# A change to a kernel

A Trainium2 kernel in raw Bass for eight cores. Each change is traced through the code before it is run; then its result is given, and at the end why.

## The inputs

From the reference program:

~~~python
kernel_name = 'mk_prb_d1_jaxref_1024_d9d627'
~~~

The reference program's inputs, by name, type and shape, before any split over the cores:

~~~text
L0_attn_x: float32 [16, 2048, 1024]
L0_attn_Wqkv: float32 [1024, 3072]
L0_attn_bqkv: float32 [3072]
L0_attn_Wproj: float32 [1024, 1024]
L0_attn_bproj: float32 [1024]
L0_attn_mapping: int32 [4096]
L0_ffn_w_gate: float32 [2816, 1024]
L0_ffn_w_up: float32 [2816, 1024]
L0_ffn_w_down: float32 [1024, 2816]
~~~

## The kernel

This version passes the check below. Parts that the changes do not touch are left out, as marked.

~~~python
import numpy as np
import ml_dtypes
import concourse.bass as bass
import concourse.mybir as mybir
from concourse.bass_utils import run_bass_kernel_spmd
from concourse.bass_core_rust import IndirectOffsetOnAxis
from contextlib import ExitStack
F32 = mybir.dt.float32
BF16 = mybir.dt.bfloat16
FP16 = mybir.dt.float16
I32 = mybir.dt.int32
U16 = mybir.dt.uint16
# ... lines 13 to 16 left out
SEQ = 2048
D = 1024
NT = SEQ // 128
NSEQ = 2
NTT = NSEQ * NT
H = 16
HP = H // 2
I3 = 3072
FI = 2816
NKC = D // 128
NIC = FI // 128
SCALE = 0.125
NSEG = 8
# ... lines 30 to 36 left out
GRID = 1.5 * 2.0 ** 32
VW = H * 65
PVG = 18
# ... lines 40 to 46 stand in the diff
CHUNKS = []
for _r in range(NKC):
    for _c0, _cw in ((0, 1024), (1024, 1024), (2048, 768)):
        CHUNKS.append(("d", _r, _c0, _cw))
for _r in range(NIC):
    CHUNKS.append(("g", _r, 0, 1024))
# ... lines 53 to 68 stand in the diff
    order += [("v", 0, kt, oc) for kt in range(4) for oc in range(2)]
    for j in range(NTT + 2):
        if j >= 2:
            order += [("p", j - 2, oc) for oc in range(2)]
        pair = j // 2 + 1
        if pair < NT:
            order += [("q", pair, 2 * (j % 2) + i) for i in range(2)]
# ... lines 76 to 85 stand in the diff
FILL = fill_order()
TURN = turn_order()
class Sem:
# ... lines 89 to 91 left out
    def inc(self, inst, n=1):
        inst.then_inc(self.h, n)
        self.v += n
        return self.v
def build_nc():
    nc = bass.Bass("TRN2", target_bir_lowering=False)
    xin = nc.dram_tensor("xin", [NSEQ * SEQ, D], F32, kind="ExternalInput").ap()
    Wqkv = nc.dram_tensor("Wqkv", [D, I3], F32, kind="ExternalInput").ap()
    Wproj = nc.dram_tensor("Wproj", [D, D], F32, kind="ExternalInput").ap()
    bvp = nc.dram_tensor("bvp", [2, D], F32, kind="ExternalInput").ap()
# ... lines 102 to 104 left out
    mrow = nc.dram_tensor("mrow", [2, D], I32, kind="ExternalInput").ap()
    wg = nc.dram_tensor("wg", [FI, D], F32, kind="ExternalInput").ap()
    wu = nc.dram_tensor("wu", [FI, D], F32, kind="ExternalInput").ap()
    wd = nc.dram_tensor("wd", [D, FI], F32, kind="ExternalInput").ap()
# ... lines 109 to 112 left out
    out = nc.dram_tensor("out", [NSEQ * SEQ, D], F32, kind="ExternalOutput").ap()
    partial_dram = nc.dram_tensor("partial_dram", [NSEQ * SEQ, D], F32, kind="Internal").ap()
    wdq_dram = nc.dram_tensor("wdq_dram", [D, FI], BF16, kind="Internal").ap()
    kd = [nc.dram_tensor(f"kd{s}", [(NSEG + 1) * 128, 512], BF16, kind="Internal").ap() for s in range(NSEQ)]
    vd = [nc.dram_tensor(f"vd{s}", [(NSEG + 1) * 64, VW], BF16, kind="Internal").ap() for s in range(NSEQ)]
# ... lines 118 to 120 left out
    O_D = O_W1 + 45056
    O_Q = O_D + 45056
    O_P = O_Q + 16384
    O_R = O_P + 16384
    O_END = 229344
    class Region:
        def __init__(self, start, end):
            self.at, self.end = start, end
        def place(self, name, shape, dt):
            n = 1
            for d in shape[1:]:
                n *= d
            n *= {F32: 4, I32: 4, BF16: 2, FP16: 2, U16: 2, I16: 2}[dt]
            o = self.at
            self.at += (n + 31) // 32 * 32
            assert self.at <= self.end, (name, self.at, self.end)
            return nc.alloc_sbuf_tensor_at(name, shape, dt, offset=o)
    r0 = Region(O_W0, O_W1)
    wgT = [r0.place("wgT0", [128, NKC, HU], BF16)]
    wuT = [r0.place("wuT0", [128, NKC, HU], BF16)]
    r1 = Region(O_W1, O_D)
    wgT.append(r1.place("wgT1", [128, NKC, HU], BF16))
# ... lines 143 to 149 stand in the diff
    iota = rz.place("iota", [128, 2], F32)
    mix = rz.place("mix", [128, 20], I32)
    sgi = rz.place("sgi", [1, 32], I32)
    sgb = rz.place("sgb", [1, 32], BF16)
    rk = Region(O_W1, O_D)
    Wk_sb = rk.place("Wk_sb", [128, NKC, D], BF16)
    Wv_sb = rk.place("Wv_sb", [128, NKC, D], BF16)
    xnTk = [None, rk.place("xnTk1", [128, NKC, 512], BF16)]
    vst = [rk.place(f"vst{i}", [128, HP, 65], BF16) for i in range(3)]
    ra = Region(O_D, O_Q)
    QT = [ra.place(f"QT{i}", [128, NKC, 256], BF16) for i in range(2)]
    Kb = [ra.place(f"Kb{i}", [128, 2, 512], BF16) for i in range(2)]
    Vb = [ra.place(f"Vb{i}", [128, VW], BF16) for i in range(3)]
    ssub = ra.place("ssub", [128, 1024], F32)
# ... lines 164 to 176 stand in the diff
    xn = [rr.place(f"xn{i}", [128, D], BF16) for i in range(2)]
    wrow = [rr.place(f"wrow{i}", [128, D], F32) for i in range(3)]
    wki = rr.place("wki", [128, D], I16)
    wc = [rr.place(f"wc{i}", [128, D], U16) for i in range(2)]
    rows = rr.place("rows", [128, D], BF16)
# ... lines 182 to 184 left out
    xidx = rr.place("xidx", [128, 40], I32)
# ... lines 186 to 192 left out
    FREE = rr.at
# ... lines 194 to 200 left out
    rx = Region(O_R, O_R + 4096)
    xqT = [rx.place(f"xqT{i}", [128, NKC, 128], BF16) for i in range(2)]
    rx = Region(O_R + 8192, O_R + 20480)
    xb = [rx.place(f"xb{i}", [128, D], F32) for i in range(2)]
    xc = [rx.place(f"xc{i}", [128, D], U16) for i in range(2)]
    rq, rp = Region(O_Q, O_P), Region(O_P, O_R)
    sg = [rq.place("sg0", [128, HU], F32), rp.place("sg1", [128, HU], F32)]
    su = [rq.place("su0", [128, HU], F32), rp.place("su1", [128, HU], F32)]
    xki = rq.place("xki", [128, D], I16)
    hki = rp.place("hki", [128, HU], I16)
    rh = Region(O_R + 4096, O_R + 8192)
# ... lines 212 to 214 left out
    rb = Region(O_R + 20480, O_END)
    pp = [rb.place(f"pp{i}", [128, D], F32) for i in range(2)]
    hc = [rb.place(f"hc{i}", [128, HU], U16) for i in range(2)]
    hqT = [rb.place(f"hqT{i}", [128, HB, 128], BF16) for i in range(3)]
    assert rb.at <= FREE
    with ExitStack() as st:
        psb = lambda n, s, d: st.enter_context(nc.psum_tensor(n, s, d))
        mksem = lambda n: Sem(st.enter_context(nc.semaphore(n)))
# ... lines 223 to 225 left out
        acc = [psb(f"acc{i}", [128, 512], F32) for i in range(2)]
        psG = [psS[:, 0:512], psS[:, 512:1024], psT[:].bitcast(F32)]
        psV = [psPV[:, 512 * i:512 * (i + 1)] for i in range(3)]
        psD = [acc[0][:], acc[1][:]]
        blocks = lambda ap: ap.rearrange("p (g s) -> p g s", s=16)
        spread = lambda ap, nb: ap.rearrange("p g -> p g ()").broadcast_to((128, nb, 16))
        h64 = lambda ap: ap.rearrange("p (g d) -> p g d", d=64)
        ld_ix, ld_sg, ld_c, ld_mr = mksem("ld_ix"), mksem("ld_sg"), mksem("ld_c"), mksem("ld_mr")
        ld_row, ld_wk, ld_wv, ld_wq, ld_wp = [mksem("ld_" + n) for n in ("row", "wk", "wv", "wq", "wp")]
# ... lines 235 to 246 stand in the diff
        v_ld = [mksem(f"v_ld{i}") for i in range(3)]
        s_pe, s_max, s_sub, s_exp = [mksem("s_" + n) for n in ("pe", "max", "sub", "exp")]
        pv_pe, pv_eps, pv_rcp, pv_ev = [mksem("pv_" + n) for n in ("pe", "eps", "rcp", "ev")]
        w_ld = [mksem(f"w_ld{i}") for i in range(3)]
        w_am, w_sc, w_rc, w_v, w_k, w_vh, w_rnd, w_out = [
            mksem("w_" + n) for n in ("am", "sc", "rc", "v", "k", "vh", "rnd", "out")]
        w_tr = [mksem(f"w_tr{i}") for i in range(2)]
        wd_tr = mksem("wd_tr")
        xld = [mksem(f"xld{i}") for i in range(2)]
        pld = [mksem(f"pld{i}") for i in range(2)]
        padd = [mksem(f"padd{i}") for i in range(2)]
        ost = [mksem(f"ost{i}") for i in range(2)]
        xqt = [mksem(f"xqt{i}") for i in range(2)]
        hqt = [mksem(f"hqt{i}") for i in range(3)]
        gate_done, up_done, down_u = mksem("gate_done"), mksem("up_done"), mksem("down_u")
        silu_ev, copy_ev, h_k, h_vh = mksem("silu_ev"), mksem("copy_ev"), mksem("h_k"), mksem("h_vh")
        x_bn, x_ag, x_e, x_p, x_rs, x_n = [mksem("x_" + n) for n in ("bn", "ag", "e", "p", "rs", "n")]
        x_am, x_sc, x_rc, x_v, x_k, x_vh, x_rnd, x_out = [
            mksem("x_" + n) for n in ("am", "sc", "rc", "v", "k", "vh", "rnd", "out")]
        h_mul, h_am, h_sc, h_rc, h_v, h_rnd, h_out = [
            mksem("h_" + n) for n in ("mul", "am", "sc", "rc", "v", "rnd", "out")]
        resid = mksem("resid")
        NU = 2 * NTT
# ... lines 270 to 282 stand in the diff
                        if c >= 3:
                            sync.wait_ge(w_k.h, c - 2)
                        w_ld[c % 3].inc(sync.dma_start(
                            out=wrow[c % 3][:, 0:cw],
                            in_=src[128 * r:128 * (r + 1), c0:c0 + cw]), 16)
                    if c >= 2:
# ... lines 289 to 293 left out
                                out=wdq_dram[128 * r:128 * (r + 1), c0:c0 + cw],
                                in_=wc[b % 2][:, 0:cw].bitcast(BF16)), 16)
# ... lines 296 to 308 stand in the diff
                    if c in (NCH - 6, NCH - 4):
                        t = (c - (NCH - 6)) // 2
                        sync.wait_ge(ln_ap.h, len(NORM))
                        xld[t].inc(sync.dma_start(out=xb[t][:], in_=xin[128 * t:128 * (t + 1), :]), 16)
                for t in range(2):
                    sync.wait_ge(x_out.h, t + 1)
                    if t == 0:
                        sync.wait_ge(fill_pe.h, FILL[("q", NT - 2, 3)] + 1)
                    xqt[t].inc(sync.dma_start_transpose(out=xqT[t][:], in_=xc[t][:].bitcast(BF16)), 16)
                    sync.wait_ge(x_k.h, t + 1)
                    xld[t].inc(sync.dma_start(out=xb[t][:], in_=xin[128 * (t + 2):128 * (t + 3), :]), 16)
                sync.wait_ge(w_tr[0].h, moved(NWD - 2))
                sync.wait_ge(w_tr[1].h, moved(NWD - 1))
                sync.wait_ge(fill_ev.h, FILL[("p", NTT - 1, 1)] + 1)
# ... lines 323 to 332 left out
                for s in range(0, NU + 5):
                    if s % 2 == 1:
                        t = (s + 5) // 2
                        if 4 <= t < NTT:
                            sync.wait_ge(x_k.h, t - 1)
                            xld[t % 2].inc(sync.dma_start(out=xb[t % 2][:], in_=xin[128 * t:128 * (t + 1), :]), 16)
# ... lines 339 to 364 left out
            def _(pool):
                def gather_x(e):
# ... lines 367 to 391 stand in the diff
                def norm_scale(e):
                    n = NORM[e]
                    mv, o = lnst[n % 2], lnr[n % 2]
                    pool.wait_ge(ln_ag.h, n + 1)
                    if n >= 2:
                        pool.wait_ge(ln_ap.h, n - 1)
                    ln_e.inc(pool.tensor_scalar(o[:, 2:3], mv[:, 13:14], 1e-5, None, ALU.add))
                    pool.wait_ge(ln_e.h, n + 1)
                    ln_p.inc(pool.tensor_tensor(o[:, 0:1], o[:, 2:3], mhalf[:], ALU.pow))
                    pool.wait_ge(ln_p.h, n + 1)
                    ln_rs.inc(pool.tensor_scalar(o[:, 1:2], mv[:, 12:13], o[:, 0:1], -1.0, ALU.mult, ALU.mult))
                def x_scale(t):
# ... lines 404 to 407 left out
                    x_e.inc(pool.tensor_scalar(o[:, 2:3], mv[:, 13:14], 1e-5, None, ALU.add))
                    pool.wait_ge(x_e.h, t + 1)
# ... lines 410 to 470 stand in the diff
                        x_scale(1)
                for s in range(0, NU):
# ... lines 473 to 477 left out
                    if s % 2 == 1:
                        pool.wait_ge(pld[r % 2].h, 16 * (r // 2 + 1))
                        padd[r % 2].inc(pool.dma_start(out=pp[r % 2][:], in_=xin[128 * r:128 * (r + 1), :],
                                                       accum_op=ALU.add), 16)
            @blk.tensor
            def _(pe):
                def turn_x(e):
                    n, t = TURN[e], NORM[e]
                    pe.wait_ge(ln_ap.h, t + 1)
                    if n >= 1:
                        pe.wait_ge(turn_ev.h, n)
                    m = None
                    for c in range(NKC):
                        m = pe.transpose(psT[:, 128 * c:128 * (c + 1)], xn[t % 2][:, 128 * c:128 * (c + 1)], ident[:])
                    assert turn_pe.v == n
                    turn_pe.inc(m)
# ... lines 494 to 502 left out
                def bank(n):
                    if n >= 2:
                        pe.wait_ge(fill_ev.h, n - 1)
                    assert fill_pe.v == n, (fill_pe.v, n)
                    return acc[n % 2]
                def keys(seq, hp):
                    if seq == 0 and hp == 0:
                        pe.wait_ge(ld_wk.h, 16 * NKC)
                    if hp == 0:
                        pe.wait_ge(turn_ev.h, TURN[("k", 4 * seq + 3)] + 1)
                    a = bank(FILL[("kt", seq, hp)])
                    m = None
                    for k in range(NKC):
                        m = pe.matmul(a[:], Wk_sb[:, k, 128 * hp:128 * (hp + 1)], xnTk[seq][:, k, :],
                                      start=(k == 0), stop=(k == NKC - 1))
                    fill_pe.inc(m)
                def values(seq, kt, oc):
                    if seq == 0 and kt == 0 and oc == 0:
                        pe.wait_ge(ld_wv.h, 16 * NKC)
                        pe.wait_ge(ld_row.h, 16)
                        pe.wait_ge(mk_ok.h, 1)
                    a = bank(FILL[("v", seq, kt, oc)])
                    pe.matmul(a[:], sel[:, 256:384], rows[:, 512 * oc:512 * (oc + 1)], start=True, stop=False)
                    m = None
                    for k in range(NKC):
                        m = pe.matmul(a[:], xnTk[seq][:, k, 128 * kt:128 * (kt + 1)],
                                      Wv_sb[:, k, 512 * oc:512 * (oc + 1)], start=False, stop=(k == NKC - 1))
                    fill_pe.inc(m)
                def queries(pair, f):
                    if pair == 0 and f == 0:
                        pe.wait_ge(ld_wq.h, 16 * NKC)
# ... lines 534 to 543 left out
                def scores(j):
                    b, pair = j % 2, j // 2
                    pe.wait_ge(k_ld[b].h, 32 * (j // 2 + 1))
                    pe.wait_ge(fill_ev.h, FILL[("q", pair, 3)] + 1)
# ... lines 548 to 553 left out
                    mask = rows[:, 64 * (j % NT):64 * (j % NT) + 64].rearrange("p q -> p () q").broadcast_to((128, HP, 64))
                    for par in range(2):
                        pe.matmul(h64(psS[:, 512 * par:512 * (par + 1)]), sel[:, 0:128], mask, start=True, stop=False)
                    m = None
                    for hp in range(HP):
                        for half in range(2):
                            for par in range(2):
                                m = pe.matmul(
                                    psS[64 * half:64 * half + 64, 512 * par + 64 * hp:512 * par + 64 * hp + 64],
                                    Kb[b][64 * par:64 * par + 64, half, 64 * hp:64 * hp + 64],
                                    QT[pair % 2][64 * par:64 * par + 64, hp, 128 * b + 64 * half:128 * b + 64 * half + 64],
                                    start=False, stop=(hp == HP - 1))
                    s_pe.inc(m)
                def weigh(j):
# ... lines 568 to 581 left out
                    pv_pe.inc(m)
                def project(j, oc):
                    if j == 0 and oc == 0:
                        pe.wait_ge(ld_wp.h, 16 * NKC)
                    if oc == 0:
                        pe.wait_ge(turn_ev.h, TURN[("a", j)] + 1)
                    a = bank(FILL[("p", j, oc)])
                    pe.matmul(a[:], sel[:, 128:256], rows[:, 512 * oc:512 * (oc + 1)], start=True, stop=False)
                    m = None
                    for c in range(NKC):
                        m = pe.matmul(a[:], atT[j % 2][:, c, :], Wp_sb[:, c, 512 * oc:512 * (oc + 1)],
                                      start=False, stop=(c == NKC - 1))
                    fill_pe.inc(m)
                pe.wait_ge(ld_c.h, 80)
                pe.wait_ge(sg_ok.h, 1)
# ... lines 597 to 622 stand in the diff
                    pair = j // 2 + 1
                    if pair < NT:
                        queries(pair, 2 * (j % 2))
                        queries(pair, 2 * (j % 2) + 1)
                    for e in more_fills(j):
                        if e[0] == "kt":
                            keys(e[1], e[2])
                        else:
                            values(e[1], e[2], e[3])
                    if j >= 1:
                        turn_a(j - 1)
                for s in range(NU + 3):
                    if s < NU:
# ... lines 636 to 644 left out
                        for c, (i0, iw) in enumerate(UCH):
# ... lines 646 to 648 left out
                            elif g == 0:
                                pe.wait_ge(s_sub.h, NTT)
                            elif g == 2:
# ... lines 652 to 660 left out
                            elif g == 0:
# ... lines 662 to 671 left out
                    if u >= 0:
# ... lines 673 to 676 left out
                        if u == 0:
                            pe.wait_ge(wd_tr.h, 16 * NKC)
                            pe.wait_ge(fill_ev.h, len(FILL))
                        m = None
                        for oc in range(2):
                            for k in range(HB):
                                m = pe.matmul(psD[oc], hqT[u % 3][:, k, :],
                                              wdT[:, HB * half + k, 512 * oc:512 * (oc + 1)],
# ... lines 685 to 687 left out
            def _(act):
                def quant(c):
                    cw = CHUNKS[c][3]
                    act.wait_ge(w_v.h, c + 1)
                    w_k.inc(act.activation(wki[:, 0:cw], wrow[c % 3][:, 0:cw], AF.Copy, scale=QS14, bias=-0.5))
                    act.wait_ge(w_k.h, c + 1)
                    if c >= 2:
                        act.wait_ge(w_tr[c % 2].h, moved(c - 2))
                    w_vh.inc(act.activation(wc[c % 2][:, 0:cw].bitcast(FP16), wki[:, 0:cw], AF.Copy,
                                            scale=C_MUL, bias=C_ADD))
                def apply(e):
                    n = NORM[e]
                    act.wait_ge(ln_rs.h, n + 1)
                    if n >= 2:
                        act.wait_ge(turn_pe.h, TURN[NORMED[n - 2]] + 1)
                    ln_ap.inc(act.activation(xn[n % 2][:], raw_x(e)[:], AF.Identity,
                                             bias=lnr[n % 2][:, 1:2], scale=lnr[n % 2][:, 0:1]))
                def untwist_x(e):
                    n, t = TURN[e], e[1]
                    if e[0] == "k":
                        dst = xnTk[t // 4][:, :, 128 * (t % 4):128 * (t % 4 + 1)]
                    else:
                        dst = xnT[(t // 2) % 2][:, :, 128 * (t % 2):128 * (t % 2 + 1)]
                        if t >= 4:
                            act.wait_ge(fill_pe.h, FILL[("q", t // 2 - 2, 3)] + 1)
                    act.wait_ge(turn_pe.h, n + 1)
                    assert turn_ev.v == n
                    turn_ev.inc(act.copy(dst, psT[:].rearrange("p (c t) -> p c t", t=128)))
                def untwist_a(j):
                    n = TURN[("a", j)]
                    act.wait_ge(turn_pe.h, n + 1)
                    if j >= 2:
                        act.wait_ge(fill_pe.h, FILL[("p", j - 2, 1)] + 1)
                    assert turn_ev.v == n
                    turn_ev.inc(act.copy(atT[j % 2][:], psT[:].rearrange("p (c t) -> p c t", t=128)))
                def key_out(seq, hp):
# ... lines 724 to 749 stand in the diff
                    if f == 0 and pair >= 2:
                        act.wait_ge(s_pe.h, 2 * (pair - 1))
                    assert fill_ev.v == n
                    act.activation(QT[pair % 2][:, 2 * f, :], acc[n % 2][:, 0:256], AF.Identity,
                                   bias=bq_sb[:, 2 * f:2 * f + 1], scale=1.0)
                    fill_ev.inc(act.activation(QT[pair % 2][:, 2 * f + 1, :], acc[n % 2][:, 256:512], AF.Identity,
                                               bias=bq_sb[:, 2 * f + 1:2 * f + 2], scale=1.0))
                def exponent(j):
                    act.wait_ge(s_sub.h, j + 1)
                    if j >= 2:
                        act.wait_ge(pv_pe.h, j - 1)
                    s_exp.inc(act.activation(sexp[j % 2][:], ssub[:], AF.Exp, scale=SCALE))
                def project_out(j):
                    for oc in range(2):
                        n = FILL[("p", j, oc)]
                        act.wait_ge(fill_pe.h, n + 1)
                        if j >= 2 and oc == 0:
                            act.wait_ge(p_st[j % 2].h, 16 * (j // 2))
                        assert fill_ev.v == n
                        fill_ev.inc(act.copy(po[j % 2][:, 512 * oc:512 * (oc + 1)], acc[n % 2][:]))
                    act.wait_ge(fill_ev.h, FILL[("p", j, 1)] + 1)
# ... lines 771 to 787 left out
                ld_c.inc(act.dma_start(out=onesr[:], in_=ones_in[:, :]), 16)
                ld_c.inc(act.dma_start(out=iota[:], in_=iota_in[:, :]), 16)
# ... lines 790 to 860 stand in the diff
                        quant(now[0])
                    pair = j // 2 + 1
                    if pair < NT:
                        query_out(pair, 2 * (j % 2))
                        query_out(pair, 2 * (j % 2) + 1)
                    for e in more_fills(j):
                        if e[0] == "kt":
                            key_out(e[1], e[2])
# ... lines 869 to 881 left out
                for s in range(0, NU + 2):
# ... lines 883 to 891 left out
                    if hq_now:
# ... lines 893 to 895 left out
                        elif u == 0:
# ... lines 897 to 901 left out
                    if s < NU:
                        for c, (i0, iw) in enumerate(UCH):
# ... lines 904 to 917 left out
            def _(dve):
# ... lines 919 to 956 left out
                def norm_stats(e):
                    n = NORM[e]
# ... lines 959 to 966 stand in the diff
                    ln_bn.inc(dve.bn_stats(st_[:, 6:12], x[:, 512:1024]))
                def norm_aggr(e):
                    n = NORM[e]
                    dve.wait_ge(ln_bn.h, 2 * (n + 1))
                    ln_ag.inc(dve.bn_aggr(lnst[n % 2][:, 12:14], lnst[n % 2][:, 0:12]))
                def score_max(j):
                    dve.wait_ge(s_pe.h, j + 1)
                    s_max.inc(dve.tensor_reduce(smax[:], h64(psS[:]), AX.X, ALU.max))
                def score_sub(j):
# ... lines 976 to 978 left out
                    s_sub.inc(dve.tensor_tensor(h64(ssub[:]), h64(psS[:]),
# ... lines 980 to 983 left out
                def weight_sum(j):
                    dve.wait_ge(pv_pe.h, j + 1)
# ... lines 986 to 1028 left out
                ix_ok.inc(dve.tensor_scalar(xidx[:, 0:20], mix[:], 2047.0, 0.0, ALU.min, ALU.add))
                ix_ok.inc(dve.tensor_scalar(xidx[:, 20:40], mix[:], 2047.0, 2048.0, ALU.min, ALU.add))
# ... lines 1031 to 1034 left out
                dve.wait_ge(sg_int.h, 1)
                sg_ok.inc(dve.tensor_scalar_min(sgb[:], sgi[:], float(NSEG)))
                dve.memset(kzero[:], 0.0)
# ... lines 1038 to 1044 stand in the diff
                dve.wait_ge(mk_f.h, 1)
                dve.wait_ge(zero_ok.h, 1)
                mk_ok.inc(dve.tensor_scalar(rows[0:2, :], mrf[:], 1.0, -8e9, ALU.min, ALU.mult))
                dve.wait_ge(sg_ps.h, 1)
                dve.wait_ge(ld_c.h, 80)
                kv_ix.inc(dve.tensor_scalar(kgi[:], psS[:, 0:32], 128.0, iota[:, 0:1], ALU.mult, ALU.add))
                sgp = psS[:, 0:32].rearrange("p (j h) -> p j h", h=2)
# ... lines 1052 to 1059 stand in the diff
                    for n in behind.get(c, []):
                        norm_stats(NORMED[n])
                        norm_aggr(NORMED[n])
                left = False
                for j in range(NTT + 1):
# ... lines 1065 to 1080 left out
                        weight_recip(j - 1)
                    if now:
# ... lines 1083 to 1094 stand in the diff
                        w_rescale(now[0])
                        w_recip(now[1])
                        w_divide(now[1])
                    if j < NTT and now and now[-1] == NCH - 1:
                        left = True
                    elif left:
# ... lines 1101 to 1118 left out
                for s in range(0, NU + 4):
                    r = (s - 5) // 2
                    if s % 2 == 1 and 0 <= r < NTT:
                        dve.wait_ge(down_u.h, 2 * (r + 1))
                        dve.wait_ge(padd[r % 2].h, 16 * (r // 2 + 1))
                        for oc in range(2):
                            resid.inc(dve.tensor_add(pp[r % 2][:, 512 * oc:512 * (oc + 1)], psD[oc],
                                                     pp[r % 2][:, 512 * oc:512 * (oc + 1)]))
# ... lines 1127 to 1176 left out
def kernel(L0_attn_x, L0_attn_Wqkv, L0_attn_bqkv, L0_attn_Wproj, L0_attn_bproj,
# ... lines 1178 to 1183 left out
    consts = dict(
        Wqkv=np.ascontiguousarray(np.asarray(L0_attn_Wqkv, np.float32)),
        bvp=np.ascontiguousarray(np.stack([bproj, bqkv[2 * D:3 * D]])),
        bqk=np.ascontiguousarray(bqkv[0:2 * D].reshape(2 * NKC, 128).T),
        Wproj=np.ascontiguousarray(np.asarray(L0_attn_Wproj, np.float32)),
# ... lines 1189 to 1208 left out
~~~

## The check

Each version is built for the chip and then run in the instruction-level simulator with its race detector on. The run must end, and the outputs must be finite and agree with the reference within bounds. A version can fail by a data race, a semaphore race, a deadlock, NaN or inf, wrong values, a read of memory that it has not written, or a refusal by the build. The simulator fills memory that was never written with NaN and refuses most reads of bytes that still belong to an earlier tile.

## Change 1, to the kernel above

~~~diff
--- before.py
+++ after.py
@@ -40,7 +40,8 @@
 NKT = 8
 def norm_order():
     order = [("k", i) for i in range(4)] + [("q", j) for j in range(4)]
-    order += [("k", i) for i in range(4, NKT)] + [("q", j) for j in range(4, NTT)]
+    order += [("q", 4), ("k", 4), ("k", 5), ("q", 5), ("k", 6), ("k", 7)]
+    order += [("q", j) for j in range(6, NTT)]
     return {e: n for n, e in enumerate(order)}
 NORM = norm_order()
 NORMED = list(NORM)
@@ -53,16 +54,23 @@
     CHUNKS.append(("u", _r, 0, 1024))
 NCH = len(CHUNKS)
 NWD = 3 * NKC
-NPRO = 13
+NPRO = 11
 CHUNK_END = [min(NCH, NPRO + ((j + 1) * (NCH - NPRO) + 30) // (NTT - 1)) for j in range(NTT)]
 def slot_chunks(j):
     return list(range(CHUNK_END[j - 1] if j else NPRO, CHUNK_END[j]))
+MORE = [("kt", 1, hp) for hp in range(HP)] + [("v", 1, kt, oc) for kt in range(4) for oc in range(2)]
 def more_fills(j):
-    if j < 4:
-        return [("kt", 1, 2 * j), ("kt", 1, 2 * j + 1)]
+    if j < 2:
+        return []
     if j < 8:
-        return [("v", 1, j - 4, 0), ("v", 1, j - 4, 1)]
-    return []
+        return MORE[2 * (j - 2):2 * (j - 2) + 2]
+    return MORE[j + 4:j + 5]
+def turned_in(j):
+    first = {0: [("q", 4), ("k", 4), ("k", 5)], 1: [("q", 5), ("k", 6), ("k", 7)]}
+    return first.get(j, [("q", j + 4)] if j + 4 < NTT else [])
+def normed_in(j):
+    first = {0: [("k", 6), ("k", 7)], 1: [("q", 6), ("q", 7)]}
+    return first.get(j, [("q", j + 6)] if j + 6 < NTT else [])
 def fill_order():
     order = [("kt", 0, hp) for hp in range(HP)]
     order += [("q", 0, f) for f in range(4)]
@@ -76,10 +84,9 @@
         order += more_fills(j)
     return {e: n for n, e in enumerate(order)}
 def turn_order():
-    order = NORMED[0:NKT + 4]
+    order = NORMED[0:8]
     for j in range(NTT + 1):
-        if j + 4 < NTT:
-            order.append(("q", j + 4))
+        order += turned_in(j)
         if j >= 1:
             order.append(("a", j - 1))
     return {e: n for n, e in enumerate(order)}
@@ -143,7 +150,7 @@
     wuT.append(r1.place("wuT1", [128, NKC, HU], BF16))
     wdT = Region(O_D, O_Q).place("wdT", [128, NIC, D], BF16)
     rz = Region(O_W0, O_W1)
-    xgk = [rz.place(f"xgk{i}", [128, D], F32) for i in range(NKT)]
+    xgk = [rz.place(f"xgk{i}", [128, D], F32) for i in range(8)]
     ktst = rz.place("ktst", [128, NSEG, HP, 64], BF16)
     kzero = rz.place("kzero", [128, 512], BF16)
     onesr = rz.place("onesr", [1, 128], BF16)
@@ -164,13 +171,14 @@
     sexp = [ra.place(f"sexp{i}", [128, 1024], BF16) for i in range(2)]
     atk = [ra.place(f"atk{i}", [128, PVG * 64], BF16) for i in range(2)]
     atT = [ra.place(f"atT{i}", [128, NKC, 128], BF16) for i in range(2)]
+    xnTk[0] = Region(ra.at, ra.at + 8192).place("xnTk0", [128, NKC, 512], BF16)
     po = [ra.place(f"po{i}", [128, D], F32) for i in range(2)]
+    vst.append(ra.place("vst3", [128, HP, 65], BF16))
     rkx = Region(O_D, O_Q)
     mri = rkx.place("mri", [2, D], I32)
     mrf = rkx.place("mrf", [2, D], F32)
     Wq_sb = Region(O_Q, O_P).place("Wq_sb", [128, NKC, D], BF16)
     Wp_sb = Region(O_P, O_R).place("Wp_sb", [128, NKC, D], BF16)
-    xnTk[0] = Region(O_P, O_R).place("xnTk0", [128, NKC, 512], BF16)
     rr = Region(O_R, O_END)
     xnT = [rr.place(f"xnT{i}", [128, NKC, 256], BF16) for i in range(2)]
     xg = [rr.place(f"xg{i}", [128, D], F32) for i in range(2)]
@@ -235,12 +243,13 @@
         ix_ok, sg_int, sg_ok, sg_ps, kv_ix = [mksem(n) for n in ("ix_ok", "sg_int", "sg_ok", "sg_ps", "kv_ix")]
         zero_ok, mk_f, mk_ok, vst_ok = [mksem(n) for n in ("zero_ok", "mk_f", "mk_ok", "vst_ok")]
         xk_ld = [mksem(f"xk_ld{i}") for i in range(NKT)]
+        xq_ld = [mksem(f"xq_ld{i}") for i in range(4)]
         xg_ld = [mksem(f"xg_ld{i}") for i in range(2)]
         ln_bn, ln_ag, ln_e, ln_p, ln_rs, ln_ap = [mksem("ln_" + n) for n in ("bn", "ag", "e", "p", "rs", "ap")]
         turn_pe, turn_ev = mksem("turn_pe"), mksem("turn_ev")
         fill_pe, fill_ev = mksem("fill_pe"), mksem("fill_ev")
-        kt_st = mksem("kt_st")
-        v_st = [mksem(f"v_st{i}") for i in range(3)]
+        kt_st = [mksem(f"kt_st{i}") for i in range(2)]
+        v_st = [mksem(f"v_st{i}") for i in range(4)]
         z_st = mksem("z_st")
         p_st = [mksem(f"p_st{i}") for i in range(2)]
         k_ld = [mksem(f"k_ld{i}") for i in range(2)]
@@ -270,13 +279,23 @@
         UCH = [(0, 512), (512, 512), (1024, 384)]
         moved = lambda c: 16 * (c // 2 + 1)
         def raw_x(e):
-            return xgk[e[1]] if e[0] == "k" else xg[e[1] % 2]
+            if e[0] == "k":
+                return xgk[e[1] % 4]
+            return xgk[4 + e[1]] if e[1] < 4 else xg[e[1] % 2]
         def value_store(seq, kt, oc):
             return 8 * seq + 2 * kt + oc
+        v_stored = lambda seq: 16 * 2 * (seq + 1)
         with nc.Block() as blk:
             @blk.sync
             def _(sync):
                 for c in range(NCH + 2):
+                    if c == 3:
+                        sync.wait_ge(vst_ok.h, 1)
+                        for seq in range(NSEQ):
+                            z_st.inc(sync.dma_start(out=kd[seq][NSEG * 128:, :], in_=kzero[:]), 16)
+                            for oc in range(2):
+                                z_st.inc(sync.dma_start(out=vd[seq][NSEG * 64:, 520 * oc:520 * (oc + 1)],
+                                                        in_=vst[0][0:64, :, :].rearrange("p h e -> p (h e)")), 16)
                     if c < NCH:
                         kind, r, c0, cw = CHUNKS[c]
                         src = {"d": wd, "g": wg, "u": wu}[kind]
@@ -296,13 +315,14 @@
                         else:
                             dst = (wgT if kind == "g" else wuT)[r // HB]
                             if b == NWD:
-                                sync.wait_ge(ln_ap.h, NKT + 4)
-                                sync.wait_ge(kt_st.h, 32)
+                                sync.wait_ge(ln_ap.h, NORM[("k", NKT - 1)] + 1)
+                                sync.wait_ge(kt_st[0].h, 32)
+                                sync.wait_ge(kt_st[1].h, 32)
                                 sync.wait_ge(z_st.h, 96)
                             if b == NWD + 2 * HB:
                                 sync.wait_ge(fill_pe.h, FILL[("v", 1, 3, 1)] + 1)
-                                for i in range(3):
-                                    sync.wait_ge(v_st[i].h, 16 * len(range(i, 16, 3)))
+                                for i in range(4):
+                                    sync.wait_ge(v_st[i].h, v_stored(1))
                             w_tr[b % 2].inc(sync.dma_start_transpose(
                                 out=dst[:, :, 128 * (r % HB):128 * (r % HB + 1)],
                                 in_=wc[b % 2][:].bitcast(BF16)), 16)
@@ -367,25 +387,30 @@
                     if e[0] == "k":
                         t = e[1]
                         col = 20 * (t // 4) + 16 + t % 4
+                        if t >= 4:
+                            pool.wait_ge(ln_ap.h, NORM[("k", t - 4)] + 1)
                         xk_ld[t].inc(pool.indirect_dma_start(
-                            xgk[t][:], None, xin[:, :], IndirectOffsetOnAxis(xidx[:, col:col + 1], 0)), 16)
+                            xgk[t % 4][:], None, xin[:, :], IndirectOffsetOnAxis(xidx[:, col:col + 1], 0)), 16)
                     else:
                         q = e[1]
                         col = 20 * (q // NT) + q % NT
-                        if q >= 2:
+                        if q >= 6:
                             pool.wait_ge(ln_ap.h, NORM[("q", q - 2)] + 1)
-                        xg_ld[q % 2].inc(pool.indirect_dma_start(
-                            xg[q % 2][:], None, xin[:, :], IndirectOffsetOnAxis(xidx[:, col:col + 1], 0)), 16)
-                def gather_kv(j):
+                        ld = xq_ld[q] if q < 4 else xg_ld[q % 2]
+                        ld.inc(pool.indirect_dma_start(
+                            raw_x(e)[:], None, xin[:, :], IndirectOffsetOnAxis(xidx[:, col:col + 1], 0)), 16)
+                def gather_k(j):
                     seq, jj = j // NT, j % NT
                     if j >= 2:
                         pool.wait_ge(s_pe.h, j - 1)
-                    if j >= 3:
-                        pool.wait_ge(pv_pe.h, j - 2)
                     for half in range(2):
                         k_ld[j % 2].inc(pool.indirect_dma_start(
                             Kb[j % 2][:, half, :], None, kd[seq][:, :],
                             IndirectOffsetOnAxis(kgi[:, 2 * jj + half:2 * jj + half + 1], 0)), 16)
+                def gather_v(j):
+                    seq, jj = j // NT, j % NT
+                    if j >= 3:
+                        pool.wait_ge(pv_pe.h, j - 2)
                     v_ld[j % 3].inc(pool.indirect_dma_start(
                         Vb[j % 3][:], None, vd[seq][:, :],
                         IndirectOffsetOnAxis(vgi[:, jj:jj + 1], 0)), 16)
@@ -410,61 +435,72 @@
                     x_p.inc(pool.tensor_tensor(o[:, 0:1], o[:, 2:3], mhalf[:], ALU.pow))
                     pool.wait_ge(x_p.h, t + 1)
                     x_rs.inc(pool.tensor_scalar(o[:, 1:2], mv[:, 12:13], o[:, 0:1], -1.0, ALU.mult, ALU.mult))
-                for c in range(NKC):
+                for c in range(4):
                     ld_wk.inc(pool.dma_start(out=Wk_sb[:, c, :], in_=Wqkv[128 * c:128 * (c + 1), D:2 * D]), 16)
                 pool.wait_ge(ix_ok.h, 2)
                 for i in range(4):
                     gather_x(("k", i))
+                for c in range(4, NKC):
+                    ld_wk.inc(pool.dma_start(out=Wk_sb[:, c, :], in_=Wqkv[128 * c:128 * (c + 1), D:2 * D]), 16)
                 gather_x(("q", 0))
                 gather_x(("q", 1))
+                for c in range(4):
+                    ld_wq.inc(pool.dma_start(out=Wq_sb[:, c, :], in_=Wqkv[128 * c:128 * (c + 1), 0:D]), 16)
+                norm_scale(("k", 0))
+                norm_scale(("k", 1))
+                for c in range(4, NKC):
+                    ld_wq.inc(pool.dma_start(out=Wq_sb[:, c, :], in_=Wqkv[128 * c:128 * (c + 1), 0:D]), 16)
+                norm_scale(("k", 2))
+                norm_scale(("k", 3))
+                gather_x(("q", 2))
+                gather_x(("q", 3))
                 pool.wait_ge(zero_ok.h, 1)
                 ld_row.inc(pool.dma_start(out=rows[2:4, :], in_=bvp[:, :]), 16)
                 for c in range(NKC):
-                    ld_wq.inc(pool.dma_start(out=Wq_sb[:, c, :], in_=Wqkv[128 * c:128 * (c + 1), 0:D]), 16)
-                norm_scale(("k", 0))
-                norm_scale(("k", 1))
-                for c in range(NKC):
                     ld_wv.inc(pool.dma_start(out=Wv_sb[:, c, :], in_=Wqkv[128 * c:128 * (c + 1), 2 * D:3 * D]), 16)
-                norm_scale(("k", 2))
-                norm_scale(("k", 3))
                 norm_scale(("q", 0))
-                gather_x(("q", 2))
                 norm_scale(("q", 1))
-                gather_x(("q", 3))
-                for i in range(4, NKT):
-                    gather_x(("k", i))
+                gather_x(("q", 4))
+                gather_x(("k", 4))
+                gather_x(("k", 5))
+                gather_x(("q", 5))
                 norm_scale(("q", 2))
                 norm_scale(("q", 3))
-                gather_x(("q", 4))
-                gather_x(("q", 5))
-                for i in range(4, NKT):
-                    norm_scale(("k", i))
-                norm_scale(("q", 4))
-                norm_scale(("q", 5))
                 pool.wait_ge(kv_ix.h, 3)
                 pool.wait_ge(z_st.h, 96)
-                pool.wait_ge(kt_st.h, 16)
-                for i in range(3):
-                    pool.wait_ge(v_st[i].h, 16 * len(range(i, 8, 3)))
-                gather_kv(0)
-                pool.wait_ge(fill_pe.h, FILL[("v", 0, 3, 1)] + 1)
-                for c in range(NKC):
+                pool.wait_ge(kt_st[0].h, 16)
+                pool.wait_ge(kt_st[1].h, 16)
+                gather_k(0)
+                gather_x(("k", 6))
+                gather_x(("k", 7))
+                for c in range(4):
+                    ld_wp.inc(pool.dma_start(out=Wp_sb[:, c, :], in_=Wproj[128 * c:128 * (c + 1), :]), 16)
+                norm_scale(("q", 4))
+                norm_scale(("k", 4))
+                for i in range(4):
+                    pool.wait_ge(v_st[i].h, v_stored(0))
+                gather_v(0)
+                for c in range(4, NKC):
                     ld_wp.inc(pool.dma_start(out=Wp_sb[:, c, :], in_=Wproj[128 * c:128 * (c + 1), :]), 16)
                 gather_x(("q", 6))
+                norm_scale(("k", 5))
+                norm_scale(("q", 5))
                 for j in range(NTT):
                     if j + 1 < NTT:
                         if j + 1 == NT:
-                            pool.wait_ge(kt_st.h, 32)
-                            for i in range(3):
-                                pool.wait_ge(v_st[i].h, 16 * len(range(i, 16, 3)))
+                            for i in range(2):
+                                pool.wait_ge(kt_st[i].h, 32)
+                            for i in range(4):
+                                pool.wait_ge(v_st[i].h, v_stored(1))
                         pool.wait_ge(s_max.h, j + 1)
+                        gather_k(j + 1)
                         if j >= 1:
                             pool.wait_ge(pv_pe.h, j)
-                        gather_kv(j + 1)
+                        gather_v(j + 1)
                     if j + 7 < NTT:
                         gather_x(("q", j + 7))
-                    if j + 6 < NTT:
-                        norm_scale(("q", j + 6))
+                    for e in normed_in(j):
+                        norm_scale(e)
                     if j == NTT - 4:
                         x_scale(0)
                     if j == NTT - 2:
@@ -597,26 +633,31 @@
                 sg_ps.inc(pe.matmul(psS[:, 0:32], onesr[0:1, :], sgb[0:1, :], start=True, stop=True))
                 for i in range(4):
                     turn_x(("k", i))
-                for hp in range(HP):
+                for hp in range(4):
                     keys(0, hp)
                 turn_x(("q", 0))
+                for hp in range(4, 6):
+                    keys(0, hp)
                 turn_x(("q", 1))
+                for hp in range(6, HP):
+                    keys(0, hp)
                 for f in range(4):
                     queries(0, f)
-                for kt in range(4):
+                turn_x(("q", 2))
+                for kt in range(2):
                     values(0, kt, 0)
                     values(0, kt, 1)
-                turn_x(("q", 2))
                 turn_x(("q", 3))
-                for i in range(4, NKT):
-                    turn_x(("k", i))
+                for kt in range(2, 4):
+                    values(0, kt, 0)
+                    values(0, kt, 1)
                 for j in range(NTT + 1):
                     if j < NTT:
                         scores(j)
                     if j >= 1:
                         weigh(j - 1)
-                    if j + 4 < NTT:
-                        turn_x(("q", j + 4))
+                    for e in turned_in(j):
+                        turn_x(e)
                     if j >= 2:
                         project(j - 2, 0)
                         project(j - 2, 1)
@@ -724,26 +765,28 @@
                     n = FILL[("kt", seq, hp)]
                     act.wait_ge(fill_pe.h, n + 1)
                     if seq == 1 and hp == 0:
-                        act.wait_ge(kt_st.h, 16)
+                        act.wait_ge(kt_st[0].h, 16)
+                        act.wait_ge(kt_st[1].h, 16)
                     assert fill_ev.v == n
                     fill_ev.inc(act.activation(ktst[:, :, hp, :], acc[n % 2][:].rearrange("p (s i) -> p s i", i=64),
                                                AF.Identity, bias=bq_sb[:, NKC + hp:NKC + hp + 1], scale=1.0))
-                    if hp == HP - 1:
+                    if hp % 4 == 3:
+                        h0 = hp - 3
                         act.wait_ge(fill_ev.h, n + 1)
-                        kt_st.inc(act.dma_start(
-                            out=kd[seq][0:NSEG * 128, :].rearrange("(s p) c -> p s c", p=128),
-                            in_=ktst[:].rearrange("p s h i -> p s (h i)")), 16)
+                        kt_st[hp // 4].inc(act.dma_start(
+                            out=kd[seq][0:NSEG * 128, 64 * h0:64 * (hp + 1)].rearrange("(s p) c -> p s c", p=128),
+                            in_=ktst[:, :, h0:hp + 1, :].rearrange("p s h i -> p s (h i)")), 16)
                 def value_out(seq, kt, oc):
                     n, i = FILL[("v", seq, kt, oc)], value_store(seq, kt, oc)
                     act.wait_ge(fill_pe.h, n + 1)
-                    if i >= 3:
-                        act.wait_ge(v_st[i % 3].h, 16 * (i // 3))
+                    if i >= 4:
+                        act.wait_ge(v_st[i % 4].h, 16 * (i // 4))
                     assert fill_ev.v == n
-                    fill_ev.inc(act.copy(vst[i % 3][:, :, 0:64], h64(acc[n % 2][:])))
+                    fill_ev.inc(act.copy(vst[i % 4][:, :, 0:64], h64(acc[n % 2][:])))
                     act.wait_ge(fill_ev.h, n + 1)
-                    v_st[i % 3].inc(act.dma_start(
+                    v_st[i % 4].inc(act.dma_start(
                         out=vd[seq][128 * kt:128 * (kt + 1), 520 * oc:520 * (oc + 1)],
-                        in_=vst[i % 3][:].rearrange("p h e -> p (h e)")), 16)
+                        in_=vst[i % 4][:].rearrange("p h e -> p (h e)")), 16)
                 def query_out(pair, f):
                     n = FILL[("q", pair, f)]
                     act.wait_ge(fill_pe.h, n + 1)
@@ -790,71 +833,67 @@
                 ld_mr.inc(act.dma_start(out=mri[:], in_=mrow[:, :]), 16)
                 ld_c.inc(act.dma_start(out=bq_sb[:], in_=bqk[:, :]), 16)
                 act.wait_ge(ld_c.h, 80)
-                for i in range(3):
-                    quant(i)
-                    apply(("k", i))
-                    untwist_x(("k", i))
+                quant(0)
+                apply(("k", 0))
+                apply(("k", 1))
+                untwist_x(("k", 0))
+                apply(("k", 2))
+                untwist_x(("k", 1))
                 apply(("k", 3))
+                untwist_x(("k", 2))
                 untwist_x(("k", 3))
-                act.wait_ge(vst_ok.h, 1)
-                for seq in range(NSEQ):
-                    z_st.inc(act.dma_start(out=kd[seq][NSEG * 128:, :], in_=kzero[:]), 16)
-                    for oc in range(2):
-                        z_st.inc(act.dma_start(out=vd[seq][NSEG * 64:, 520 * oc:520 * (oc + 1)],
-                                               in_=vst[0][0:64, :, :].rearrange("p h e -> p (h e)")), 16)
+                apply(("q", 0))
+                key_out(0, 0)
+                quant(1)
+                key_out(0, 1)
+                apply(("q", 1))
+                key_out(0, 2)
+                key_out(0, 3)
+                untwist_x(("q", 0))
+                quant(2)
+                key_out(0, 4)
+                key_out(0, 5)
+                apply(("q", 2))
+                untwist_x(("q", 1))
+                key_out(0, 6)
                 quant(3)
-                apply(("q", 0))
-                for hp in range(3):
-                    key_out(0, hp)
+                key_out(0, 7)
+                query_out(0, 0)
+                query_out(0, 1)
+                apply(("q", 3))
+                query_out(0, 2)
+                query_out(0, 3)
                 quant(4)
-                apply(("q", 1))
-                for hp in range(3, 6):
-                    key_out(0, hp)
-                quant(5)
-                for hp in range(6, HP):
-                    key_out(0, hp)
-                untwist_x(("q", 0))
-                untwist_x(("q", 1))
-                quant(6)
-                apply(("q", 2))
-                for f in range(4):
-                    query_out(0, f)
+                untwist_x(("q", 2))
+                apply(("q", 4))
                 act.wait_ge(z_st.h, 96)
-                quant(7)
-                apply(("q", 3))
                 value_out(0, 0, 0)
                 value_out(0, 0, 1)
+                quant(5)
                 value_out(0, 1, 0)
-                quant(8)
                 value_out(0, 1, 1)
+                untwist_x(("q", 3))
+                apply(("k", 4))
+                quant(6)
                 value_out(0, 2, 0)
                 value_out(0, 2, 1)
-                quant(9)
+                quant(7)
                 value_out(0, 3, 0)
                 value_out(0, 3, 1)
-                untwist_x(("q", 2))
-                untwist_x(("q", 3))
-                apply(("k", 4))
-                untwist_x(("k", 4))
-                quant(10)
-                apply(("k", 5))
-                untwist_x(("k", 5))
-                quant(11)
-                apply(("k", 6))
-                untwist_x(("k", 6))
-                apply(("k", 7))
-                untwist_x(("k", 7))
-                apply(("q", 4))
+                quant(8)
+                quant(9)
                 for j in range(NTT + 1):
                     now = slot_chunks(j) if j < NTT else []
                     if j == 0 or slot_chunks(j - 1):
                         quant((CHUNK_END[j - 1] if j else NPRO) - 1)
                     if j < NTT:
-                        if j + 5 < NTT:
+                        if j >= 2 and j + 5 < NTT:
                             apply(("q", j + 5))
                         exponent(j)
-                    if j + 4 < NTT:
-                        untwist_x(("q", j + 4))
+                    for i, e in enumerate(turned_in(j)):
+                        untwist_x(e)
+                        if j < 2 and 10 + 3 * j + i < 15:
+                            apply(NORMED[10 + 3 * j + i])
                     if j >= 2:
                         project_out(j - 2)
                     if len(now) == 2:
@@ -959,8 +998,10 @@
                     st_, x = lnst[n % 2], raw_x(e)
                     if e[0] == "k":
                         dve.wait_ge(xk_ld[e[1]].h, 16)
+                    elif e[1] < 4:
+                        dve.wait_ge(xq_ld[e[1]].h, 16)
                     else:
-                        dve.wait_ge(xg_ld[e[1] % 2].h, 16 * (e[1] // 2 + 1))
+                        dve.wait_ge(xg_ld[e[1] % 2].h, 16 * (e[1] // 2 - 1))
                     if n >= 2:
                         dve.wait_ge(ln_rs.h, n - 1)
                     ln_bn.inc(dve.bn_stats(st_[:, 0:6], x[:, 0:512]))
@@ -1038,7 +1079,8 @@
                 dve.memset(vst[0][:, :, 0:64], 0.0)
                 dve.memset(vst[0][:, :, 64:65], 1.0)
                 dve.memset(vst[1][:, :, 64:65], 1.0)
-                vst_ok.inc(dve.memset(vst[2][:, :, 64:65], 1.0))
+                dve.memset(vst[2][:, :, 64:65], 1.0)
+                vst_ok.inc(dve.memset(vst[3][:, :, 64:65], 1.0))
                 dve.wait_ge(ld_mr.h, 16)
                 mk_f.inc(dve.tensor_scalar(mrf[:], mri[:], -2047.0, 0.0, ALU.add, ALU.max))
                 chunk(0)
@@ -1052,8 +1094,7 @@
                 kv_ix.inc(dve.tensor_scalar(vgi[0:64, :], sgp[0:64, :, 0], 64.0, iota[0:64, 1:2], ALU.mult, ALU.add))
                 kv_ix.inc(dve.tensor_scalar(vgi[64:128, :], sgp[64:128, :, 1], 64.0, iota[64:128, 1:2],
                                             ALU.mult, ALU.add))
-                behind = {0: [0], 1: [1], 2: [2, 3], 3: [4], 4: [5], 5: [6], 6: [7],
-                          8: [8], 9: [9], 10: [10], 11: [11], 12: [12, 13]}
+                behind = {0: [0, 1, 2, 3], 1: [4, 5], 2: [6], 3: [7], 5: [8], 6: [9], 8: [10], 9: [11]}
                 for c in range(NPRO):
                     if c >= 1:
                         chunk(c)
@@ -1083,12 +1124,12 @@
                         w_divide(now[0])
                     if j >= 1:
                         attend_out(j - 1)
-                    if j + 6 < NTT:
-                        norm_stats(("q", j + 6))
+                    for e in normed_in(j):
+                        norm_stats(e)
                     if len(now) == 2:
                         w_absmax(now[1])
-                    if j + 6 < NTT:
-                        norm_aggr(("q", j + 6))
+                    for e in normed_in(j):
+                        norm_aggr(e)
                     if len(now) == 2:
                         w_round(now[0])
                         w_scale(now[1])
~~~

### Trace

1. Hunks in order.
- `norm_order`: q4, k4, k5, q5, k6, k7 now follow q3, and q6 onward follow those.
- `NPRO` 13 to 11; `MORE`, `more_fills`, `turned_in`, `normed_in` are new or rewritten; `turn_order` uses `turned_in`.
- `xgk` keeps 8 tiles; `raw_x` puts k in `xgk[t % 4]`, q0 to q3 in `xgk[4..7]`, later q in `xg`.
- `xnTk0` moves from the Wp region onto `po`; `vst3` is added.
- Semaphores: `xq_ld[4]`, `kt_st` becomes two, `v_st` becomes four.
- Sync: the zero stores move here at `c == 3`; waits before the wg/wu transposes are rewritten.
- Pool: `gather_kv` splits into `gather_k` and `gather_v`; prologue reordered; loop uses `normed_in`.
- PE, Act and DVE: prologues reordered; loops use `turned_in` and `normed_in`; `behind` changed.

2. Space. In `ra` (45056 bytes): QT 8192, Kb 4096, Vb 3×2080 = 6240, ssub 4096, sexp 4096, atk 4608, atT 4096. That is 35424. `xnTk0` takes 35424 to 43616, the same as `po`'s 8192. `vst3` is 1040 bytes padded to 1056, ending at 44672. It fits by 384 bytes.

3. Does `po` overwrite `xnTk0` too soon? `project_out(0)` waits `fill_pe` past `("p", 0, 0)`, which comes after every `("v", 0, ...)` in FILL, so the last reader is done. Wp no longer shares bytes with `xnTk0`, so dropping Pool's old `fill_pe` wait is covered.

4. Chunk counts. NTT = 32 and NCH = 24 + 44 = 68. CHUNK_END[0] = 11 + 87//31 = 13, [1] = 15, [30] = 68. Each slot holds one or two chunks before slot 31, which is empty, as `len(now) == 2` expects. MORE has 16 entries: j = 2..7 take pairs 0 to 11, j = 8..11 take 12 to 15, and later slices are empty.

5. Store semaphores. Value stores 0 to 15 over four slots give 2 each per sequence: 32, then 64, equal to `v_stored`. `kt_st[0]` and `kt_st[1]` get 16 per sequence, and `key_out(1, 0)` waits for both before reusing `ktst`. The zero stores are 6 DMAs, 96. Act no longer waits `vst_ok`, but it waits `z_st` 96, whose DMAs sync issues only after `sync.wait_ge(vst_ok.h, 1)`.

6. NORM by hand: k0–k3 = 0–3, q0–q3 = 4–7, q4 = 8, k4 = 9, k5 = 10, q5 = 11, k6 = 12, k7 = 13, q6 = 14, q7 = 15, q8 = 16. Pool's `norm_scale` calls run k0–k3, q0–q3, q4, k4, k5, q5, then k6, k7 at j = 0, q6, q7 at j = 1, q8 at j = 2. The order matches. DVE's `behind` covers 0 to 11, then `normed_in`. Act applies 0 to 9 in the prologue, 10, 11, 12 at j = 0, 13, 14 at j = 1, and q7 (15) at j = 2. Those orders match as well.

7. Raw buffers. k4 reuses `xgk[0]` after `ln_ap` 1. q4 and q5 are the first users of `xg`, with `xg_ld` targets 16*(4//2-1) = 16; q6 needs 32. The W0 overwrite waits `ln_ap` at 14, which includes q0 to q3. These agree.

8. Do the prologues make progress? `apply(q4)`, n = 8, needs `norm_scale(q4)`. Pool reaches that after `kt_st` 16 on both semaphores (all of `key_out(0, *)`, already done by Act) and `gather_x(k6)`, `gather_x(k7)`, which wait `ln_ap` 3 and 4. `apply(k4)` needs `norm_scale(k4)`, which Pool reaches before its `v_st` waits. `norm_scale(k5)` and `norm_scale(q5)` follow `gather_v(0)`, whose `v_st` 32 comes from values that Act stores without needing either. `gather_x(("q", 6))` waits `ln_ap` NORM[q4]+1 = 9, also met. The body of `chunk` is left out.

9. Loop, j = 0. Act: `untwist_x(q4)`, `apply(k5)`, `untwist_x(k4)`, `apply(q5)`, `untwist_x(k5)`, `apply(k6)`. Pool: waits `s_max` 1, `gather_k(1)`, `gather_v(1)`, then `gather_x(("q", 7))`, which waits `ln_ap` NORM[q5]+1 = 12. `apply(q5)` needs `ln_rs` 12, given by `norm_scale(q5)` before the loop. It passes. Then `norm_scale(k6)` and `norm_scale(k7)` give `ln_rs` 13 and 14; k7 (n = 13) waits `ln_ap` n-1 = 12, met. `apply(k6)` brings `ln_ap` to 13.

10. Loop, j = 1. Pool's order is the suspicion: does the gather still come after the scale that it indirectly needs? The lines are
`if j + 7 < NTT: gather_x(("q", j + 7))`, then `for e in normed_in(j): norm_scale(e)`.
At j = 1 the gather is q8. Since 8 >= 6 it runs `pool.wait_ge(ln_ap.h, NORM[("q", q - 2)] + 1)` = NORM[q6]+1 = 15, because q8 and q6 share `xg[0]`.
`ln_ap` is incremented only in `apply`, once per call in NORM order, so 15 needs `apply(q6)`. Act issues it at j = 1, i = 1: NORMED[10 + 3 + 1] = NORMED[14] = q6. Its first line is `act.wait_ge(ln_rs.h, n + 1)`, that is `ln_rs` 15.
`ln_rs` is incremented only by `norm_scale`; the fifteenth call is `norm_scale(q6)`, the first element of `normed_in(1)`. Pool reaches it only after the q8 gather's wait.

11. Can something else lift the counters? Calls of `norm_scale` before that point: 12 in the prologue and 2 at j = 0, so `ln_rs` stops at 14. Act can finish `apply(k7)`, n = 13, so `ln_ap` stops at 14. Pool waits for 15 of `ln_ap`; Act waits for 15 of `ln_rs`. Each engine's stream is in order, so neither goes past its wait. In the old code `norm_scale(q6)` ran at j = 0, one slot before the q8 gather; the new `normed_in(0)` gives that slot to k6 and k7. The cycle is closed.

12. Who stops with them? Act cannot reach `untwist_x(k7)`, so PE cannot turn a0 (`turn_ev` is short) and sync, DVE and PE run dry behind them. No timing avoids it.

13. Remaining places. `gather_v(j + 1)` waits `pv_pe` j, enough for Vb's three slots; `gather_k` waits `s_pe` j-1 for two slots. DVE's paired `norm_stats(k6)`, `norm_stats(k7)` need `ln_rs` 11 and 12, both given before the loop. None of these fails earlier.

14. Weighing: space, counts and buffer reuse close, while the Pool/Act cycle over `ln_ap` 15 and `ln_rs` 15 at j = 1 holds on every schedule. The forecast is a deadlock early in the attention loop, before any output is written.

Verdict before the run: it deadlocks (chance of passing: 2 in 100).

### Result

The version deadlocked.

~~~text
DeadlockException: Deadlock detected!
simulate(): machine quiescent with 5 timeline(s) still parked — deadlock:
  Core 0: ACT waits for PL, PL waits for ACT.
  Core 0: ACT is stuck at I-12424 (EventSemaphore, just before kernel.py:744): ln_rs (Sem136) is 14 and must be >= 15. PL I-1139 (TensorScalarPtr, kernel.py:427) would add 1, but comes 9 instructions after I-1130, where PL is stuck; 25 more instructions would add to it.
  Core 0: PL is stuck at I-1130 (EventSemaphore, just before kernel.py:400): ln_ap (Sem137) is 14 and must be >= 15. ACT I-12426 (Activation, kernel.py:744) would add 1, but comes 2 instructions after I-12424, where ACT is stuck; 25 more instructions would add to it.
  Core 0: PE is stuck at I-2519 (EventSemaphore, just before kernel.py:536): turn_ev (Sem139) is 13 and must be >= 14. ACT I-12428 (TensorCopy, kernel.py:756) would add 1, but comes 4 instructions after I-12424, where ACT is stuck; 58 more instructions would add to it.
  Core 0: SP is stuck at I-215 (EventSemaphore, just before kernel.py:312): w_out (Sem174) is 13 and must be >= 14. DVE I-15192 (TensorTensor, kernel.py:985) would add 1, but comes 5 instructions after I-15187, where DVE is stuck; 54 more instructions would add to it.
  Core 0: DVE is stuck at I-15187 (EventSemaphore, just before kernel.py:980): w_vh (Sem172) is 13 and must be >= 14. ACT I-12433 (Activation, kernel.py:737) would add 1, but comes 9 instructions after I-12424, where ACT is stuck; 54 more instructions would add to it.
~~~

## Trying a fix

Steps 10 and 11 found it: PL's `ln_ap` 14 of 15 is the q8 gather's wait, ACT's `ln_rs` 14 of 15 is `apply(q6)`'s. The repair must put `norm_scale(q6)` ahead of that gather; swapping the two in Pool's loop keeps the new `normed_in`.

~~~diff
--- before.py
+++ after.py
@@ -498,8 +498,8 @@
                             pool.wait_ge(pv_pe.h, j)
                         gather_v(j + 1)
+                    for e in normed_in(j):
+                        norm_scale(e)
                     if j + 7 < NTT:
                         gather_x(("q", j + 7))
-                    for e in normed_in(j):
-                        norm_scale(e)
                     if j == NTT - 4:
                         x_scale(0)
~~~

At j = 1 the scales need `ln_ap` 13 and 14, given by k6 and k7, and rows gathered earlier. They lift `ln_rs` to 16, so `apply(q6)` frees the q8 gather. Later slots scale q(j+6), gathered one slot before, so no new cycle appears. No count or byte total changes. The remaining risk is a race or wait hidden beyond slot 1, partly in left-out lines; passing is likely. Chance of passing: 84 in 100.

The patched version passed the check.

The run confirms the cure: the cycle is gone and no later fault shows in the simulator; the patched version was not run on a chip. It keeps all of the change's reordering. Only `j = 1` needed the swap, though. At `j = 0` and from `j = 2` on, `gather_x(("q", j + 7))` now also stands behind the same slot's `norm_scale`, which waits for DVE's `ln_ag`; nothing there needs that order.

## Why change 1 failed

Each engine passes its waits in program order, so an increment that stands behind an engine's own wait cannot help to release that wait, even through another engine.

The kernel before the change had the same gather wait and the same gather-then-scale order, and q6 had the same place in `NORM`. Its loop ran `norm_scale(("q", j + 6))`, so q6 was scaled at `j = 0`, a slot ahead. The Trainium skill's hang page lists unsatisfiable semaphore waits as a cause of hangs, so a chip would hang too (not run).

The trace in hindsight. The forecast was right, and by the real cause. Step 10 decided it, and step 11 closed it with the counts. Step 12's short `turn_ev` also agrees: 8 + 3 + 2 gives 13, with PE needing 14.

Step 8 left the body of `chunk` unseen; the result settles that the prologue gets through, since Pool and Act stop in the loop. The trace named no second fault, and the pass of the patched version bears out its space, store-count and buffer-reuse checks.

To carry over. When a change reorders work shared by two in-order engines, for each buffer-reuse wait follow the awaited increment back through the other engine, and check that what it needs is issued earlier on the waiting engine. Do so at every trip where the order of the work departs from the steady one, as at `j = 1` here.
